# Reordering the first group's weight-tile pipeline: deeper cast and split lead, next group's first tiles folded into the steps, earlier row loads and constant fills

A Trainium2 kernel in raw Bass, reviewed for correctness before it was run.

## The reference

~~~python
import numpy as np
import jax
import jax.numpy as jnp
def _softmax(x, axis=-1):
    return jax.nn.softmax(x, axis=axis)
def _gelu(x):
    return jax.nn.gelu(x, approximate=True)
def _silu(x):
    return jax.nn.silu(x)
def _sigmoid(x):
    return jax.nn.sigmoid(x)
def _layernorm(x, axis=-1, eps=1e-05):
    m = jnp.mean(x, axis=axis, keepdims=True)
    v = jnp.var(x, axis=axis, keepdims=True)
    return (x - m) / jnp.sqrt(v + eps)
def _scatter_add(tgt, idx, src, axis=0):
    return tgt.at[idx].add(src)
def _segment_sum(src, seg, n):
    return jax.ops.segment_sum(src, seg, n)
kernel_name = 'mk_decoder_preln_d1_seqx_r8_ff43dc'
def setup_inputs(seed: int=0):
    np.random.seed(seed)
    _w = jnp.asarray
    def _rec_inputs():
        import jax
        import jax.numpy as jnp
        _rk = jax.random.key(seed)
        x = -0.000125 + 0.9999 * jax.random.normal(jax.random.fold_in(_rk, 1), (2, 256, 512), jnp.float32)
        _lenS = 256 - jax.random.randint(jax.random.fold_in(_rk, 7), (2,), 0, max(1, 256 // 4) + 1, jnp.int32)
        _lenS2 = 512 - jax.random.randint(jax.random.fold_in(_rk, 8), (2,), 0, max(1, 512 // 4) + 1, jnp.int32)
        _ctx_4096P = jax.random.normal(jax.random.fold_in(_rk, 11), (2, 16, 512), jnp.float32)
        _ctx_4096c = jax.random.dirichlet(jax.random.fold_in(_rk, 511), 0.3 * jnp.ones((16,), jnp.float32), (2, 512))
        _ctx_4096t = jnp.einsum('bsk,bkd->bsd', _ctx_4096c, _ctx_4096P)
        _ctx_4096t = _ctx_4096t * jax.lax.rsqrt(jnp.mean(jnp.square(_ctx_4096t)) + 1e-12) * 0.953939
        ctx_4096 = -5.72187e-05 + 0.999849 * (_ctx_4096t + 0.3 * jax.random.normal(jax.random.fold_in(_rk, 611), (2, 512, 512), jnp.float32))
        return (x, ctx_4096)
    x, ctx_4096 = _rec_inputs()
    def _L0_attn_setup():
        import jax, jax.numpy as jnp
        import numpy as np
        H_M, P_M, G_M, N_M, K_CONV, CHUNK = (128, 64, 8, 128, 4, 128)
        D_MODEL = 512
        D_INNER = H_M * P_M
        CONV_DIM = D_INNER + 2 * G_M * N_M
        PROJ_DIM = D_INNER + CONV_DIM + H_M
        EPS = 1e-05
        def segsum(x):
            l = x.shape[-1]
            xe = jnp.broadcast_to(x[..., None], x.shape + (l,))
            m1 = jnp.tril(jnp.ones((l, l), dtype=bool), -1)
            s = jnp.cumsum(jnp.where(m1, xe, 0.0), axis=-2)
            m2 = jnp.tril(jnp.ones((l, l), dtype=bool), 0)
            return jnp.where(m2, s, -jnp.inf)
        def causal_conv(x, w, bconv):
            k = w.shape[1]
            s = x.shape[1]
            xp = jnp.pad(x, ((0, 0), (k - 1, 0), (0, 0)))
            y = sum((xp[:, i:i + s, :] * w[:, i] for i in range(k)))
            return y + bconv
        key = jax.random.key(seed)
        ks = jax.random.split(key, 8)
        B_, S = (1, 256)
        sc = 0.02
        return {'x': jax.random.normal(ks[0], (B_, S, D_MODEL), dtype=jnp.float32), 'norm_w': jnp.ones((D_MODEL,), dtype=jnp.float32), 'in_proj_w': jax.random.normal(ks[1], (PROJ_DIM, D_MODEL), dtype=jnp.float32) * sc, 'conv_w': jax.random.normal(ks[2], (CONV_DIM, K_CONV), dtype=jnp.float32) * 0.2, 'conv_b': jnp.zeros((CONV_DIM,), dtype=jnp.float32), 'dt_bias': jax.random.uniform(ks[3], (H_M,), dtype=jnp.float32) * 0.1, 'A_log': jnp.log(1.0 + 15.0 * jax.random.uniform(ks[4], (H_M,), dtype=jnp.float32)), 'Dp': jnp.ones((H_M,), dtype=jnp.float32), 'gnorm_w': jnp.ones((D_INNER,), dtype=jnp.float32), 'out_proj_w': jax.random.normal(ks[5], (D_MODEL, D_INNER), dtype=jnp.float32) * sc}
    _L0_attn_all = _L0_attn_setup()
    _L0_attn_in = {k: v for k, v in _L0_attn_all.items() if k in ('norm_w', 'in_proj_w', 'conv_w', 'conv_b', 'dt_bias', 'A_log', 'Dp', 'gnorm_w', 'out_proj_w')}
    del _L0_attn_all
    def _L0_xattn_setup():
        import jax, jax.numpy as jnp
        import numpy as np
        QMIN = 0.0
        QMAX = 255.0
        def fake_quant(x, scale, zp):
            s = scale.reshape(())
            z = zp.reshape(())
            q = jnp.clip(jnp.round(x / s + z), QMIN, QMAX)
            return (q - z) * s
        key = jax.random.key(seed)
        k1, k2 = jax.random.split(key)
        B, M, K, N = (4, 256, 512, 512)
        x1 = jax.random.normal(k1, (B, M, K), dtype=jnp.float32)
        x2 = jax.random.normal(k2, (B, K, N), dtype=jnp.float32)
        x1_scale = jnp.full((1,), 8.0 / 255.0, dtype=jnp.float32)
        x1_zp = jnp.full((1,), 128.0, dtype=jnp.float32)
        x2_scale = jnp.full((1,), 8.0 / 255.0, dtype=jnp.float32)
        x2_zp = jnp.full((1,), 128.0, dtype=jnp.float32)
        return {'x1': x1, 'x2': x2, 'x1_scale': x1_scale, 'x1_zp': x1_zp, 'x2_scale': x2_scale, 'x2_zp': x2_zp}
    _L0_xattn_all = _L0_xattn_setup()
    _L0_xattn_in = {k: v for k, v in _L0_xattn_all.items() if k in ('x1_scale', 'x1_zp', 'x2_scale', 'x2_zp')}
    del _L0_xattn_all
    def _L0_ffn_setup():
        import jax, jax.numpy as jnp
        import numpy as np
        B, L, H, Dh, M = (4, 256, 16, 32, 128)
        D = H * Dh
        key = jax.random.key(seed)
        kx, ku, kd, kp = jax.random.split(key, 4)
        x = jax.random.normal(kx, (B, L, D), dtype=jnp.float32)
        up = jax.random.normal(ku, (H, Dh, M), dtype=jnp.float32)
        down = jax.random.normal(kd, (H, M, Dh), dtype=jnp.float32)
        perm = jax.random.permutation(kp, D)
        return {'x': x, 'up': up, 'down': down, 'perm': perm}
    _L0_ffn_all = _L0_ffn_setup()
    _L0_ffn_in = {k: v for k, v in _L0_ffn_all.items() if k in ('up', 'down', 'perm')}
    del _L0_ffn_all
    return {'x': x, 'ctx_4096': ctx_4096, 'L0_attn_norm_w': _L0_attn_in['norm_w'], 'L0_attn_in_proj_w': _L0_attn_in['in_proj_w'], 'L0_attn_conv_w': _L0_attn_in['conv_w'], 'L0_attn_conv_b': _L0_attn_in['conv_b'], 'L0_attn_dt_bias': _L0_attn_in['dt_bias'], 'L0_attn_A_log': _L0_attn_in['A_log'], 'L0_attn_Dp': _L0_attn_in['Dp'], 'L0_attn_gnorm_w': _L0_attn_in['gnorm_w'], 'L0_attn_out_proj_w': _L0_attn_in['out_proj_w'], 'L0_xattn_x1_scale': _L0_xattn_in['x1_scale'], 'L0_xattn_x1_zp': _L0_xattn_in['x1_zp'], 'L0_xattn_x2_scale': _L0_xattn_in['x2_scale'], 'L0_xattn_x2_zp': _L0_xattn_in['x2_zp'], 'L0_ffn_up': _L0_ffn_in['up'], 'L0_ffn_down': _L0_ffn_in['down'], 'L0_ffn_perm': _L0_ffn_in['perm']}
def reference(x, ctx_4096, L0_attn_norm_w, L0_attn_in_proj_w, L0_attn_conv_w, L0_attn_conv_b, L0_attn_dt_bias, L0_attn_A_log, L0_attn_Dp, L0_attn_gnorm_w, L0_attn_out_proj_w, L0_xattn_x1_scale, L0_xattn_x1_zp, L0_xattn_x2_scale, L0_xattn_x2_zp, L0_ffn_up, L0_ffn_down, L0_ffn_perm):
    import jax
    import jax.numpy as jnp
    def _L0_attn_ref(x, norm_w, in_proj_w, conv_w, conv_b, dt_bias, A_log, Dp, gnorm_w, out_proj_w):
        import jax, jax.numpy as jnp
        import numpy as np
        H_M, P_M, G_M, N_M, K_CONV, CHUNK = (128, 64, 8, 128, 4, 128)
        D_MODEL = 512
        D_INNER = H_M * P_M
        CONV_DIM = D_INNER + 2 * G_M * N_M
        PROJ_DIM = D_INNER + CONV_DIM + H_M
        EPS = 1e-05
        def segsum(x):
            l = x.shape[-1]
            xe = jnp.broadcast_to(x[..., None], x.shape + (l,))
            m1 = jnp.tril(jnp.ones((l, l), dtype=bool), -1)
            s = jnp.cumsum(jnp.where(m1, xe, 0.0), axis=-2)
            m2 = jnp.tril(jnp.ones((l, l), dtype=bool), 0)
            return jnp.where(m2, s, -jnp.inf)
        def causal_conv(x, w, bconv):
            k = w.shape[1]
            s = x.shape[1]
            xp = jnp.pad(x, ((0, 0), (k - 1, 0), (0, 0)))
            y = sum((xp[:, i:i + s, :] * w[:, i] for i in range(k)))
            return y + bconv
        b, s, _ = x.shape
        residual = x
        h = x * jax.lax.rsqrt(jnp.mean(x * x, axis=-1, keepdims=True) + EPS) * norm_w
        proj = jnp.einsum('bsd,od->bso', h, in_proj_w)
        gate = proj[..., :D_INNER]
        hBC = proj[..., D_INNER:D_INNER + CONV_DIM]
        dt = proj[..., D_INNER + CONV_DIM:]
        hBC = jax.nn.silu(causal_conv(hBC, conv_w, conv_b))
        hid = hBC[..., :D_INNER].reshape(b, s, H_M, P_M)
        B = hBC[..., D_INNER:D_INNER + G_M * N_M].reshape(b, s, G_M, N_M)
        C = hBC[..., D_INNER + G_M * N_M:].reshape(b, s, G_M, N_M)
        dt = jax.nn.softplus(dt + dt_bias)
        A = -jnp.exp(A_log)
        pad = -s % CHUNK
        D_res = Dp[None, None, :, None] * hid
        hid_dt = hid * dt[..., None]
        A_full = A[None, None, :] * dt
        def padseq(t):
            return jnp.pad(t, [(0, 0), (0, pad)] + [(0, 0)] * (t.ndim - 2))
        hid_dt, A_full, Bp, Cp = (padseq(hid_dt), padseq(A_full), padseq(B), padseq(C))
        S = s + pad
        c, l = (S // CHUNK, CHUNK)
        hc = hid_dt.reshape(b, c, l, H_M, P_M)
        Ac = A_full.reshape(b, c, l, H_M).transpose(0, 3, 1, 2)
        rep = H_M // G_M
        Bh = jnp.repeat(Bp.reshape(b, c, l, G_M, N_M), rep, axis=3)
        Ch = jnp.repeat(Cp.reshape(b, c, l, G_M, N_M), rep, axis=3)
        A_cs = jnp.cumsum(Ac, axis=-1)
        L = jnp.exp(segsum(Ac))
        M = jnp.einsum('bcihn,bcjhn->bcijh', Ch, Bh) * jnp.transpose(L, (0, 2, 3, 4, 1))
        Y_diag = jnp.einsum('bcijh,bcjhp->bcihp', M, hc)
        decay_states = jnp.exp(A_cs[..., -1:] - A_cs)
        states = jnp.einsum('bclhn,bhcl,bclhp->bchpn', Bh, decay_states, hc)
        A_last = jnp.pad(A_cs[..., -1], ((0, 0), (0, 0), (1, 0)))
        decay_chunk = jnp.exp(segsum(A_last))
        states_cat = jnp.concatenate([jnp.zeros_like(states[:, :1]), states], axis=1)
        prev_states = jnp.einsum('bhij,bjhpn->bihpn', decay_chunk, states_cat)[:, :-1]
        Y_off = jnp.einsum('bclhn,bchpn,bhcl->bclhp', Ch, prev_states, jnp.exp(A_cs))
        y = (Y_diag + Y_off).reshape(b, S, H_M, P_M)[:, :s] + D_res
        y = y.reshape(b, s, D_INNER)
        yg = y * jax.nn.silu(gate)
        gsz = D_INNER // G_M
        ygr = yg.reshape(b, s, G_M, gsz)
        ygr = ygr * jax.lax.rsqrt(jnp.mean(ygr * ygr, axis=-1, keepdims=True) + EPS)
        y = ygr.reshape(b, s, D_INNER) * gnorm_w
        out = jnp.einsum('bsd,od->bso', y, out_proj_w)
        return residual + out
    def _L0_xattn_ref(x1, x2, x1_scale, x1_zp, x2_scale, x2_zp):
        import jax, jax.numpy as jnp
        import numpy as np
        QMIN = 0.0
        QMAX = 255.0
        def fake_quant(x, scale, zp):
            s = scale.reshape(())
            z = zp.reshape(())
            q = jnp.clip(jnp.round(x / s + z), QMIN, QMAX)
            return (q - z) * s
        q1 = fake_quant(x1, x1_scale, x1_zp)
        q2 = fake_quant(x2, x2_scale, x2_zp)
        return jnp.matmul(q1, q2)
    def _L0_ffn_ref(x, up, down, perm):
        import jax, jax.numpy as jnp
        import numpy as np
        B, L, H, Dh, M = (4, 256, 16, 32, 128)
        D = H * Dh
        b, l, Dm = x.shape
        h, d = (up.shape[0], up.shape[1])
        unperm = jnp.argsort(perm)
        t = x.reshape(b * l, Dm)
        t = t[:, perm]
        t = t.reshape(b * l, h, d)
        t = jnp.einsum('bhd,hdm->bhm', t, up)
        t = jax.nn.gelu(t, approximate=False)
        t = jnp.einsum('bhm,hmd->bhd', t, down)
        t = t.reshape(b * l, h * d)
        t = t[:, unperm]
        out = t.reshape(b, l, Dm)
        return out
    x = x + _L0_attn_ref(_layernorm(x, axis=-1), L0_attn_norm_w, L0_attn_in_proj_w, L0_attn_conv_w, L0_attn_conv_b, L0_attn_dt_bias, L0_attn_A_log, L0_attn_Dp, L0_attn_gnorm_w, L0_attn_out_proj_w)
    x = x + _L0_xattn_ref(_layernorm(x, axis=-1), ctx_4096, L0_xattn_x1_scale, L0_xattn_x1_zp, L0_xattn_x2_scale, L0_xattn_x2_zp)
    x = x + _L0_ffn_ref(_layernorm(x, axis=-1), L0_ffn_up, L0_ffn_down, L0_ffn_perm)
    return x
_drawn_inputs = setup_inputs
def setup_inputs(seed=0):
    import zlib
    import numpy as np
    out = dict(_drawn_inputs(seed))
    spreads = {'L0_attn_norm_w': (1.0, 0.2),
     'L0_attn_conv_b': (0.0, 0.1),
     'L0_attn_Dp': (1.0, 0.2),
     'L0_attn_gnorm_w': (1.0, 0.2)}
    factors = {}
    for name, (base, spread) in spreads.items():
        noise = np.random.default_rng([zlib.crc32(name.encode()), seed]).standard_normal(out[name].shape)
        drawn = base * np.exp(spread * noise) if base else spread * noise
        out[name] = jnp.asarray(drawn.astype(out[name].dtype))
    for name, factor in factors.items():
        out[name] = (out[name] * factor).astype(out[name].dtype)
    return out
~~~

## The kernel before

This version passed the check below.

Parts that the change does not touch are left out, as marked.

~~~python
from contextlib import ExitStack
import concourse.bass as bass
from concourse import mybir
F32 = mybir.dt.float32
F32R = mybir.dt.float32r
BF16 = mybir.dt.bfloat16
I32 = mybir.dt.int32
ALU = mybir.AluOpType
ACT = mybir.ActivationFunctionType
AX_X = mybir.AxisListType.X
P = 128
BATCH, SEQ, D = 2, 256, 512
TOK = BATCH * SEQ
TT = TOK // P
DK = D // P
GROUPS, HEADS, HD = 8, 128, 64
GH = HEADS // GROUPS
INNER = HEADS * HD
GC = INNER // GROUPS
CT = GC // P
NIN = 2 + 2 * CT
NCONV = 2 + CT
TAPS = 4
PAR = TAPS + 1
EPS = 1e-5
W_RING, RAW_RING = 6, 3
WO_RING, RAWO_RING = 4, 2
CTX = 512
CUT = -1e30
FH, FD, FM = 16, 32, 128
MAGIC = 1.5 * 2.0 ** 23
def since(base, i, ring):
    return base + max(i + 1 - ring, 0)
def wait(eng, sem, value):
    if isinstance(value, int) and value <= 0:
        return
    eng.wait_ge(sem, value)
def decoder_layer(nc, x, ctx_in, w_in, w_dt, w_out, conv_par, norm_w, dt_bias, a_log, d_skip,
                  gnorm, quant, up, down, perm, perm_by_part, out):
    acs_dram = nc.dram_tensor("acs_parts", [3, HEADS, TOK], BF16, kind="Internal").ap()
    with ExitStack() as ctx:
        def sb(name, shape, dt=F32):
            return ctx.enter_context(nc.sbuf_tensor(name, shape, dt))
        def psum(name, shape):
            return ctx.enter_context(nc.psum_tensor(name, shape, F32))
        def sem(name):
            return ctx.enter_context(nc.semaphore(name))
        res = sb("res", [P, TT, D])
        h_hi = sb("h_hi", [P, DK, TOK], F32R)
        h_lo = sb("h_lo", [P, DK, TOK], F32R)
        raw = sb("raw", [P, RAW_RING, DK * P])
        w_hi = sb("w_hi", [P, W_RING, DK * P], F32R)
        w_lo = sb("w_lo", [P, W_RING, DK * P], F32R)
        rawo = sb("rawo", [P, RAWO_RING, D])
        wo_hi = sb("wo_hi", [P, WO_RING, D], F32R)
# ... lines 56 to 70 left out
        sqsum = sb("sqsum", [P, TOK])
        mov = sb("mov", [P, 4, TOK], BF16)
        sta = sb("sta", [P, 4, TOK], BF16)
        cut = sb("cut", [P, 2 * BATCH, P], BF16)
        ident_b = sb("ident_b", [P, P], BF16)
# ... lines 76 to 121 left out
        s_rows = sem("rows_loaded")
        s_df = sem("diff_ready")
        s_exp = sem("exp_done")
        s_m = sem("decay_ready")
# ... lines 126 to 147 left out
        s_nlo = sem("normed_lo")
        s_u = sem("layernormed")
        s_res = sem("residual_started")
        s_dt = sem("dt_projected")
        s_dtv = sem("dt_vector")
        s_dta = sem("dt_scalar")
        s_dtt = sem("dt_turned")
        s_dtT = sem("dt_kept")
        s_skip = sem("skip_spread")
        s_rows1 = sem("rows_of_ones")
        s_vt = sem("vector_tap")
        s_pa = sem("prologue_scalar")
        s_pp = sem("prologue_gpsimd")
        s_acs = sem("acs_stored")
        s_ctx = sem("context_loaded")
        s_ffw = sem("ffn_loaded")
# ... lines 164 to 178 left out
        r1, r2, one_row, sp_r = z[:, 0, :], z[:, 1, :], sq[:, :], sqsum[:, :]
        parts = gate[:, 6:8, :].bitcast(BF16).rearrange("p a n -> p (a n)")[:, 0:3 * TOK].rearrange(
            "p (r n) -> p r n", r=3)
        wdt_raw = rawo[:, 0, :]
        dt_slot = WO_RING - 1
        ctx_raw = gate[:, :, :].rearrange("p a n -> p (a n)").rearrange("p (b k n) -> p b k n", b=BATCH, k=DK)
        q2 = hdt[:, 0:2, :].rearrange("p a n -> p (a n)").bitcast(BF16).rearrange(
            "p (b k n) -> p b k n", b=BATCH, k=DK)
        e1 = hdt[:, 2:4, :].rearrange("p a (b n) -> p (a b) n", b=2)
        q1 = eA[:, 0, :, :].rearrange("p a n -> p (a n)").bitcast(BF16).rearrange("p (t d) -> p t d", t=TT)
        q1T = eA[:, 1, :, :].rearrange("p a n -> p (a n)").bitcast(BF16).rearrange("p (k n) -> p k n", k=DK)
        ones_bf = eB[:, 0, 0, :].bitcast(BF16)[:, 0:P]
        ident_bf = eB[:, 0, 1, :].bitcast(BF16)[:, 0:P]
        perm_row_i = z[:, 0, :].bitcast(I32)
        perm_row = z[:, 1, :]
        iota_row = th[:, 0, :]
        perm_col_i = gth[:, 0:DK].bitcast(I32)
        perm_col = gth[:, DK:2 * DK]
        dcol = gth[:, 2 * DK:3 * DK]
        take = w_hi[:, 0:DK, :]
        put = w_lo[:, 0:DK, :]
        up_sb = bc[:, 0, :].rearrange("p (a m) -> p a m", a=DK)
        down_sb = bc[:, 1, :].rearrange("p (h d) -> p h d", h=FH)
        fT = hdt[:, 0:2, :].rearrange("p a (b n) -> p (a b) n", b=2)
        gel = [hid, gate]
        def turned_bank(k):
            return (ps_df if k < 2 else ps_o)[:, k % 2, :]
        def first_tiles(n, ahead):
            if isinstance(n, int) and n < 2:
                return (ahead, 4) if n == 0 else (4, 4)
            return (0, 4)
        def bank_in(n, i):
            if isinstance(n, int) and n == 0 and i % 4 >= 2:
                return ps_o[:, i % 2, :]
            return ps_in[:, i % 2, :]
        loops = GROUPS
        last_m = GROUPS - 1
        block = ctx.enter_context(nc.Block())
        @block.sync
        def _(sp):
            for t in range(TT):
                sp.dma_start(res[:, t, :], x[t * P:(t + 1) * P, :]).then_inc(s_x[t], 16)
            loads = [(nw[:, :], norm_w), (hcol[:, 0:1], dt_bias), (hcol[:, 1:2], a_log), (d2[:, :], d_skip),
                     (gn_in[:, :], gnorm), (convp[:, :, :], conv_par),
                     (qs[:, :], quant.partition_broadcast(P))]
            for dst, src in loads:
                sp.dma_start(dst, src).then_inc(s_par, 16)
            sp.dma_start(wdt_raw, w_dt).then_inc(s_wdt, 16)
            def rows(g):
                for q in range(4):
                    src = acs_dram[:, bass.ds(g * GH + 4 * q, 4), :]
                    sp.dma_start(mov[32 * q:32 * q + 3, :, :], src).then_inc(s_rows, 16)
                    sp.dma_start(sta[32 * q + 3:32 * q + 6, :, :], src).then_inc(s_rows, 16)
            def load_in(n, i):
                wait(sp, s_lo, since(NIN * n, i, RAW_RING))
                sp.dma_start(raw[:, i % RAW_RING, :], w_in[bass.ds(n, 1), i, :, :]
                             .rearrange("a p c -> (a p) c")).then_inc(s_raw[i % RAW_RING], 16)
            def load_out(m, q):
                wait(sp, s_olo, since(CT * m, q, RAWO_RING))
                sp.dma_start(rawo[:, q % RAWO_RING, :], w_out[bass.ds(m, 1), q, :, :]
                             .rearrange("a p c -> (a p) c")).then_inc(s_rawo[q % RAWO_RING], 16)
            def iteration(n, do_in, do_ssd):
                m = n - 1
                for i in range(NIN):
                    if do_in:
                        load_in(n, i)
                    if do_ssd and i >= 13 and i % 2:
                        load_out(m, (i - 13) // 2)
                    if not do_ssd and i == 13:
                        sp.wait_ge(s_dtv, 4)
                        sp.dma_start(acs_dram.rearrange("r h t -> h r t"), parts).then_inc(s_acs, 16)
                if do_in:
                    if do_ssd:
                        sp.wait_ge(s_df, 3 * CT * m + 3 * CT)
                    else:
                        sp.wait_ge(s_acs, 16)
                        sp.wait_ge(s_rows1, 2)
                    rows(n)
                if do_ssd:
                    for q in range(3, CT):
                        load_out(m, q)
            iteration(0, True, False)
            iteration(1, True, True)
            with sp.Fori(2, loops) as n:
                iteration(n, True, True)
            iteration(loops, False, True)
            sp.wait_ge(s_z, CT * loops)
            sp.dma_start(ctx_raw, ctx_in.rearrange("b (k p) n -> p b k n", p=P)).then_inc(s_ctx, 16)
            sp.wait_ge(s_zlo, CT * loops)
            sp.wait_ge(s_sq, CT * loops)
            sp.wait_ge(s_gate, CT * loops)
            sp.wait_ge(s_t, (CT + 2) * loops)
            sp.dma_start(up_sb, up).then_inc(s_ffw, 16)
            sp.dma_start(down_sb, down).then_inc(s_ffw, 16)
            sp.dma_start(perm_row_i, perm.partition_broadcast(P)).then_inc(s_ffw, 16)
            sp.dma_start(perm_col_i, perm_by_part).then_inc(s_ffw, 16)
            for t in range(TT):
                sp.wait_ge(s_store, t + 1)
                sp.dma_start(out[t * P:(t + 1) * P, :], res[:, t, :]).then_inc(s_out, 16)
            sp.wait_ge(s_out, 16 * TT)
        @block.gpsimd
        def _(pool):
            pool.memset(ident[:, :], 0.0).then_inc(s_pp, 1)
            pool.memset(half[:, :, :], -0.5).then_inc(s_pp, 1)
            pool.memset(cut[:, :, :], 0.0).then_inc(s_pp, 1)
            pool.memset(sel[:, :], 1.0).then_inc(s_pp, 1)
            pool.wait_ge(s_pp, 4)
            pool.affine_select(out=ident[:, :], in_=ident[:, :], compare_op=ALU.not_equal, fill=1.0, base=0,
                               pattern=[[-1, P]], channel_multiplier=1).then_inc(s_pp, 1)
            pool.affine_select(out=cut[:, :, :], in_=cut[:, :, :], compare_op=ALU.is_ge, fill=CUT, base=0,
                               pattern=[[0, 2 * BATCH], [1, P]], channel_multiplier=-1).then_inc(s_pp, 1)
            pool.affine_select(out=sel[:, :], in_=sel[:, :], compare_op=ALU.is_ge, fill=0.0, base=0,
                               pattern=[[1, P]], channel_multiplier=-HD).then_inc(s_pp, 1)
            pool.wait_ge(s_pp, 7)
            pool.affine_select(out=sel[:, :], in_=sel[:, :], compare_op=ALU.is_ge, fill=0.0, base=HD - 1,
                               pattern=[[-1, P]], channel_multiplier=HD).then_inc(s_pp, 1)
            pool.wait_ge(s_var, 2)
            pool.tensor_tensor(rstds[:, :, :], rstds[:, :, :], half[:, :, :], ALU.pow).then_inc(s_rst, 1)
            def split_in(n, i):
                pool.wait_ge(s_hi, NIN * n + i + 1)
                wait(pool, s_in, since(NIN * n, i, W_RING))
                pool.tensor_tensor(w_lo[:, i % W_RING, :], raw[:, i % RAW_RING, :],
                                   w_hi[:, i % W_RING, :].bitcast(F32), ALU.subtract).then_inc(s_lo, 1)
            def split_out(m, q):
                pool.wait_ge(s_ohi, CT * m + q + 1)
                wait(pool, s_ou, since(CT * m, q, WO_RING))
                pool.tensor_tensor(wo_lo[:, q % WO_RING, :], rawo[:, q % RAWO_RING, :],
                                   wo_hi[:, q % WO_RING, :].bitcast(F32), ALU.subtract).then_inc(s_olo, 1)
            def iteration(n, do_in, do_ssd):
                m = n - 1
                if do_in:
                    for i in range(*first_tiles(n, 0)):
                        split_in(n, i)
                        if not do_ssd and i == 0:
                            pool.wait_ge(s_pa, 2)
                            pool.tensor_tensor(wo_lo[:, dt_slot, :], wdt_raw, wo_hi[:, dt_slot, :].bitcast(F32),
                                               ALU.subtract).then_inc(s_pp, 1)
                for t in range(CT):
                    if do_in:
                        for i in (4 + 2 * t, 5 + 2 * t):
                            if i < NIN:
                                split_in(n, i)
                    if not do_ssd and t in (0, 1):
                        pool.memset((sta if t else mov)[:, :, :], 1.0 if t else -1.0).then_inc(s_rows1, 1)
                    if not do_ssd and 2 <= t < 2 + TT:
                        pool.wait_ge(s_u, t - 1)
                        pool.tensor_tensor(res[:, t - 2, :], res[:, t - 2, :], u[:, t - 2, :], ALU.add)\
                            .then_inc(s_res, 1)
                    if do_ssd:
                        if t:
                            pool.wait_ge(s_sq, CT * m + t + 1)
                            if t > 1:
                                pool.wait_ge(s_sqs, (CT - 1) * m + t - 1)
                            pool.tensor_tensor(sqsum[:, :], sqsum[:, :], sq[:, :], ALU.add).then_inc(s_sqs, 1)
                        if t >= 4:
                            split_out(m, t - 4)
                if not do_ssd:
                    for i in range(4):
                        split_in(n + 1, i)
                if do_ssd:
                    split_out(m, 4)
                    split_out(m, 5)
                    pool.wait_ge(s_ms, m + 1)
                    pool.tensor_tensor(rgrp[:, :], ssum[:, :], half[:, 0, :], ALU.pow).then_inc(s_r, 1)
                    split_out(m, 6)
                    split_out(m, 7)
            iteration(0, True, False)
            iteration(1, True, True)
            with pool.Fori(2, loops) as n:
                iteration(n, True, True)
            iteration(loops, False, True)
            pool.wait_ge(s_conv, NCONV * loops)
            pool.iota(iota_row, [[1, D]], base=0, channel_multiplier=0,
                      allow_small_or_imprecise_dtypes=True).then_inc(s_ep, 1)
            pool.wait_ge(s_gate, CT * loops)
            pool.iota(dcol, [[P, DK]], base=0, channel_multiplier=1,
                      allow_small_or_imprecise_dtypes=True).then_inc(s_ep, 1)
            for k in range(2):
                pool.wait_ge(s_ev, 1 + 2 * k)
                pool.tensor_tensor(rstd[:, :], rstd[:, :], half[:, 0, :], ALU.pow).then_inc(s_ep, 1)
        @block.scalar
        def _(act):
            def cast_in(n, i):
                act.wait_ge(s_raw[i % RAW_RING], (NIN // RAW_RING * 16) * n + 16 * (i // RAW_RING + 1))
                wait(act, s_in, since(NIN * n, i, W_RING))
                act.activation(w_hi[:, i % W_RING, :], raw[:, i % RAW_RING, :], ACT.Copy).then_inc(s_hi, 1)
            def cast_out(m, q):
                act.wait_ge(s_rawo[q % RAWO_RING], (CT // RAWO_RING * 16) * m + 16 * (q // RAWO_RING + 1))
                wait(act, s_ou, since(CT * m, q, WO_RING))
                act.activation(wo_hi[:, q % WO_RING, :], rawo[:, q % RAWO_RING, :], ACT.Copy).then_inc(s_ohi, 1)
            def conv_dst(c):
                return bc[:, c, :] if c < 2 else hid[:, c - 2, :]
            def tap0(n, c, do_ssd):
                i = c if c < 2 else 2 * c - 1
                act.wait_ge(s_in, NIN * n + i + 1)
                if c == 0:
                    act.wait_ge(s_cur, 2 * n + 1)
                if c < 2:
                    wait(act, s_t, (CT + 2) * n)
                elif do_ssd:
                    act.wait_ge(s_z1, CT * (n - 1) + c - 1)
                act.activation(conv_dst(c), bank_in(n, i), ACT.Identity, scale=curc[:, c * PAR + 3:c * PAR + 4],
                               bias=curc[:, c * PAR + 4:c * PAR + 5]).then_inc(s_tap0, 1)
            def conv_tanh(n, c):
                act.wait_ge(s_taps, NCONV * n + c + 1)
                wait(act, s_conv, since(NCONV * n, c, 2))
                act.activation(th[:, c % 2, :], conv_dst(c), ACT.Tanh, scale=0.5).then_inc(s_cth, 1)
            def gate_tanh(n, t):
                act.wait_ge(s_in, NIN * n + 3 + 2 * t)
                wait(act, s_gate, CT * n + t)
                act.activation(gth[:, :], bank_in(n, 2 + 2 * t), ACT.Tanh, scale=0.5).then_inc(s_gth, 1)
            def exps(m, t, banks):
                for k in banks:
                    act.wait_ge(s_df, 3 * CT * m + 3 * t + k + 1)
                    if k == 0:
                        if isinstance(m, int) and m == 0 and t == 0:
                            act.wait_ge(s_res, TT)
                        wait(act, s_y, since(CT * m, t, 2))
                    dst = eA[:, t % 2, k, :] if k < 2 else eB[:, t % 2, :, :].rearrange("p a n -> p (a n)")
                    act.activation(dst, ps_df[:, (3 * t + k) % 2, :], ACT.Exp).then_inc(s_exp, 1)
            def iteration(n, do_in, do_ssd):
                m = n - 1
                if do_in:
                    for i in range(*first_tiles(n, 2)):
                        cast_in(n, i)
                    tap0(n, 0, do_ssd)
                    if not do_ssd:
                        dt_exp()
                    tap0(n, 1, do_ssd)
                    conv_tanh(n, 0)
                    conv_tanh(n, 1)
                    if not do_ssd:
                        dt_log()
                for t in range(CT):
                    if do_in:
                        if t:
                            tap0(n, t + 1, do_ssd)
                    if do_ssd and t + 1 < CT:
                        exps(m, t + 1, (0, 1))
                    if not do_ssd:
                        gate_tanh(n, t)
                    if do_in and t:
                        conv_tanh(n, t + 1)
                    if do_ssd:
                        act.wait_ge(s_z, CT * m + t + 1)
                        wait(act, s_ou, CT * m)
                        act.activation(z_hi[:, t, :], z[:, t % 2, :], ACT.Copy,
                                       scale=curs[:, CT + t:CT + t + 1]).then_inc(s_zhi, 1)
                        if t == 0:
                            wait(act, s_ss, m)
                        else:
                            wait(act, s_sqs, (CT - 1) * m + t - 1)
                        act.activation(sqsum[:, :] if t == 0 else sq[:, :], z[:, t % 2, :],
                                       ACT.Square).then_inc(s_sq, 1)
                        if t + 1 < CT:
                            exps(m, t + 1, (2,))
                    if do_in:
                        if do_ssd:
                            gate_tanh(n, t)
                        for i in (4 + 2 * t, 5 + 2 * t):
                            if i < NIN:
                                cast_in(n, i)
                    if do_ssd and t >= 4:
                        cast_out(m, t - 4)
                if do_in:
                    tap0(n, CT + 1, do_ssd)
                    conv_tanh(n, CT + 1)
                    if not do_ssd:
                        for i in range(4):
                            cast_in(n + 1, i)
                if do_ssd:
                    cast_out(m, 4)
                    cast_out(m, 5)
                if do_in:
                    exps(n, 0, (0, 1))
                if do_ssd:
                    cast_out(m, 6)
                    cast_out(m, 7)
                if do_in:
                    exps(n, 0, (2,))
            def dt_exp():
                act.wait_ge(s_dtv, 1)
                act.activation(sp_e, sp_a, ACT.Exp, scale=-1.0).then_inc(s_dta, 1)
            def dt_log():
                act.wait_ge(s_dtv, 2)
                act.activation(sp_l, sp_w, ACT.Ln).then_inc(s_dta, 1)
                act.preload_act_table(ACT.Exp)
                act.wait_ge(s_dta, 2)
                act.activation(sp_r, sp_l, ACT.Exp, scale=-1.0).then_inc(s_dta, 1)
            act.wait_ge(s_par, 16 * 7)
            act.activation(hcol[:, 2:3], hcol[:, 1:2], ACT.Exp).then_inc(s_pa, 1)
            cast_in(0, 0)
            act.wait_ge(s_nT, TT)
            for k in range(DK):
                act.activation(h_hi[:, k, :], turned_bank(k), ACT.Copy, scale=nw[:, k:k + 1]).then_inc(s_nhi, 1)
            act.wait_ge(s_wdt, 16)
            act.activation(wo_hi[:, dt_slot, :], wdt_raw, ACT.Copy).then_inc(s_pa, 1)
            cast_in(0, 1)
            iteration(0, True, False)
            iteration(1, True, True)
# ... lines 479 to 485 left out
        def _(dve):
# ... lines 487 to 491 left out
            for t in range(TT):
                dve.wait_ge(s_x[t], 16)
                dve.bn_stats(stats[:, t, :], res[:, t, :]).then_inc(s_v, 1)
            for t in range(TT):
                dve.wait_ge(s_v, t + 1)
                dve.bn_aggr(mv[:, t, :], stats[:, t, :]).then_inc(s_v, 1)
            chain[0] = 2 * TT
            dve.wait_ge(s_v, 2 * TT)
            dve.tensor_scalar(rstds[:, 0, :], mv[:, :, 1], EPS, None, ALU.add).then_inc(s_var, 1)
            dve.wait_ge(s_var, 1)
            dve.scalar_tensor_tensor(rstds[:, 1, :], rstds[:, 0, :], EPS, mv[:, :, 1], ALU.mult, ALU.add)\
               .then_inc(s_var, 1)
            dve.wait_ge(s_rst, 1)
            for t in range(TT):
                dve.tensor_scalar(v[:, t, :], res[:, t, :], mv[:, t, 0:1], rstds[:, 1, t:t + 1],
                                  ALU.subtract, ALU.mult).then_inc(s_nt, 1)
            dve.memset(ones[:, :], 1.0)
# ... lines 509 to 516 left out
            def dt_abs():
                dve.wait_ge(s_dt, 1)
                step(dve.tensor_scalar(sp_v, ps_y[:, :], hcol[:, 0:1], None, ALU.add))
                dve.scalar_tensor_tensor(sp_a, sp_v, -1.0, sp_v, ALU.mult, ALU.max).then_inc(s_dtv, 1)
            def dt_w():
                dve.wait_ge(s_dta, 1)
                dve.tensor_scalar(sp_w, sp_e, 1.0, None, ALU.add).then_inc(s_dtv, 1)
                dve.wait_ge(s_dtv, 2)
                step(dve.tensor_scalar(sp_a, sp_w, -1.0, None, ALU.add))
                step(dve.tensor_tensor(sp_c, sp_e, sp_a, ALU.subtract))
            def dt_sum():
                dve.wait_ge(s_dta, 3)
                step(dve.tensor_tensor(sp_c, sp_c, sp_r, ALU.mult))
                step(dve.tensor_tensor(sp_c, sp_c, sp_l, ALU.add))
                dve.scalar_tensor_tensor(dt_h, sp_v, 0.0, sp_c, ALU.max, ALU.add).then_inc(s_dtv, 1)
                dve.wait_ge(s_dtv, 3)
                step(dve.tensor_scalar(r1, dt_h, hcol[:, 2:3], -1.0, ALU.mult, ALU.mult))
            def dt_keep():
# ... lines 535 to 540 left out
            def running_sums():
                for b in range(BATCH):
                    seq = slice(b * SEQ, (b + 1) * SEQ)
                    step(dve.tensor_tensor_scan(acs[:, seq], one_row[:, seq], r1[:, seq], 0.0, ALU.mult, ALU.add))
                step(dve.tensor_copy(parts[:, 0, :], acs))
            def other_parts():
                step(dve.tensor_tensor(r1, acs, parts[:, 0, :], ALU.subtract))
                step(dve.tensor_copy(parts[:, 1, :], r1))
                step(dve.tensor_tensor(r2, r1, parts[:, 1, :], ALU.subtract))
                dve.tensor_copy(parts[:, 2, :], r2).then_inc(s_dtv, 1)
            def layernormed():
                for t in range(TT):
                    dve.tensor_scalar(u[:, t, :], res[:, t, :], mv[:, t, 0:1], rstds[:, 0, t:t + 1],
                                      ALU.subtract, ALU.mult).then_inc(s_u, 1)
                dve.tensor_scalar(skipgn[:, :, CT:2 * CT], gn_in[:, :].rearrange("p (g t) -> p g t", g=GROUPS),
                                  0.5, None, ALU.mult).then_inc(s_v, 1)
# ... lines 557 to 560 left out
            def conv_dst(c):
                return bc[:, c, :] if c < 2 else hid[:, c - 2, :]
            def taps(n, c):
                i = c if c < 2 else 2 * c - 1
                dve.wait_ge(s_tap0, NCONV * n + c + 1)
                y = conv_dst(c).rearrange("p (b s) -> p b s", b=BATCH)
                src = bank_in(n, i).rearrange("p (b s) -> p b s", b=BATCH)
                for a in range(1, TAPS):
                    last = dve.scalar_tensor_tensor(y[:, :, a:], src[:, :, 0:SEQ - a],
                                                    curc[:, c * PAR + 3 - a:c * PAR + 4 - a], y[:, :, a:],
                                                    ALU.mult, ALU.add)
                    if a < TAPS - 1:
                        last.then_inc(s_vt, 1)
                        dve.wait_ge(s_vt, (TAPS - 2) * (NCONV * n + c) + a)
                last.then_inc(s_taps, 1)
            def conv_silu(n, c):
                dve.wait_ge(s_cth, NCONV * n + c + 1)
                dve.scalar_tensor_tensor(conv_dst(c), th[:, c % 2, :], 1.0, conv_dst(c), ALU.add, ALU.mult)\
                   .then_inc(s_conv, 1)
            def gated(n, t):
                dve.wait_ge(s_gth, CT * n + t + 1)
                if isinstance(n, int) and n == 0 and t == 6:
                    dve.wait_ge(s_acs, 16)
                dve.scalar_tensor_tensor(gate[:, t, :], gth[:, :], 1.0, bank_in(n, 2 + 2 * t), ALU.add, ALU.mult)\
                   .then_inc(s_gate, 1)
            def turned(n, t):
# ... lines 587 to 611 left out
            def iteration(n, do_in, do_ssd):
# ... lines 613 to 623 left out
                if do_in:
                    dve.wait_ge(s_cur, 2 * n + (2 if do_ssd else 1))
                    taps(n, 0)
                    if not do_ssd:
                        dt_abs()
                    taps(n, 1)
                    conv_silu(n, 0)
                    conv_silu(n, 1)
                    if not do_ssd:
                        dt_w()
                if do_ssd:
                    dve.wait_ge(s_curs, m + 1)
                for t in range(CT):
                    if do_in and t:
                        taps(n, t + 1)
                    if do_ssd:
                        dve.wait_ge(s_y, CT * m + t + 1)
                        wait(dve, s_sq, since(CT * m, t, 2))
                        dve.scalar_tensor_tensor(z[:, t % 2, :], hid[:, t, :], curs[:, t:t + 1], ps_y[:, :],
                                                 ALU.mult, ALU.add).then_inc(s_z1, 1)
                        dve.wait_ge(s_z1, CT * m + t + 1)
                        dve.tensor_tensor(z[:, t % 2, :], z[:, t % 2, :], gate[:, t, :], ALU.mult).then_inc(s_z, 1)
                    if not do_ssd:
                        gated(n, t)
                    if do_in and t:
                        conv_silu(n, t + 1)
                    if do_ssd:
# ... lines 651 to 657 left out
                        if t + 1 < CT:
                            decays_b(m, t + 1)
                    if not do_ssd and t == 1:
                        dt_keep()
                    if do_in:
                        if do_ssd:
                            gated(n, t)
                        if t:
                            turned(n, t - 1)
                    if not do_ssd and t < 4:
                        (dt_sum, running_sums, other_parts, layernormed)[t]()
                if do_in:
                    taps(n, CT + 1)
                    conv_silu(n, CT + 1)
                if do_ssd:
                    dve.wait_ge(s_ss, m + 1)
                    dve.tensor_scalar(ssum[:, :], ps_y[:, 0:TT], 1.0 / (4 * GC), EPS, ALU.mult, ALU.add)\
                       .then_inc(s_ms, 1)
                if do_in:
# ... lines 677 to 680 left out
                if do_ssd:
                    dve.wait_ge(s_r, m + 1)
                    dve.wait_ge(s_oin, m + 1)
                    for t in (2, 3, 0, 1):
                        if t == 0:
                            dve.wait_ge(s_ou, CT * (m + 1))
                        src = ps_in[:, t - 2, :] if t >= 2 else ps_o[:, t, :]
                        dve.scalar_tensor_tensor(res[:, t, :], src, rgrp[:, t:t + 1], res[:, t, :],
                                                 ALU.mult, ALU.add).then_inc(s_ofi if t >= 2 else s_of, 1)
            iteration(0, True, False)
            iteration(1, True, True)
# ... lines 692 to 695 left out
            def layernorm(k):
                for t in range(TT):
                    step(dve.bn_stats(stats[:, t, :], res[:, t, :]))
                    step(dve.bn_aggr(mv[:, t, :], stats[:, t, :]))
                dve.tensor_scalar(rstd[:, :], mv[:, :, 1], EPS, None, ALU.add).then_inc(s_ev, 1)
                dve.wait_ge(s_ep, 3 + k)
                for t in range(TT):
                    last = dve.tensor_scalar(e1[:, t, :], res[:, t, :], mv[:, t, 0:1], rstd[:, t:t + 1],
                                             ALU.subtract, ALU.mult)
                    step(last) if t < TT - 1 or k == 0 else last.then_inc(s_ev, 1)
            def quantise(dst, src, s):
                step(dve.tensor_scalar(src, src, qd[:, s:s + 1], qs[:, 2 * s + 1:2 * s + 2], ALU.mult, ALU.add))
                step(dve.tensor_scalar(src, src, 0.0, 255.0, ALU.max, ALU.min))
                return dve.tensor_scalar(dst, src, MAGIC, -(MAGIC + 128.0), ALU.add, ALU.add)
            for s in range(2):
                step(dve.reciprocal(qd[:, s:s + 1], qs[:, 2 * s:2 * s + 1]))
                step(dve.tensor_scalar(qd[:, 2 + s:3 + s], qs[:, 2 * s + 1:2 * s + 2], -128.0, None, ALU.add))
            step(dve.tensor_tensor(qd[:, 4:5], qs[:, 0:1], qs[:, 2:3], ALU.mult))
            step(dve.scalar_tensor_tensor(qd[:, 5:6], qd[:, 2:3], -1.0, qd[:, 4:5], ALU.mult, ALU.mult))
# ... lines 715 to 726 left out
            for t in range(TT):
                step(dve.tensor_scalar(res[:, t, :], res[:, t, :], rowq[:, t:t + 1], None, ALU.add))
            for k in range(DK):
                dve.wait_ge(s_et, k + 1)
                dve.tensor_copy(q1T[:, k, :], (ps_t if k % 2 else ps_y)[:, :].bitcast(BF16)[:, 0:TOK])\
                   .then_inc(s_evq, 1)
            for t in range(TT):
                if t == 0:
                    dve.wait_ge(s_et, DK + 1)
                step(dve.scalar_tensor_tensor(res[:, t, :], ps_df[:, t // 2, :], qd[:, 5:6], res[:, t, :],
                                              ALU.mult, ALU.add))
                dve.wait_ge(s_et, DK + 2 + t)
                src = ps_in[:, t - 2, :] if t >= 2 else ps_o[:, t, :]
                step(dve.scalar_tensor_tensor(res[:, t, :], src, qd[:, 4:5], res[:, t, :], ALU.mult, ALU.add))
            dve.wait_ge(s_ffw, 64)
            layernorm(1)
# ... lines 743 to 760 left out
            for t in range(TT):
                dve.wait_ge(s_ft, 3 * DK + t + 1)
                dve.tensor_tensor(res[:, t, :], res[:, t, :], ps_df[:, t % 2, :], ALU.add).then_inc(s_store, 1)
        @block.tensor
        def _(pe):
            def split3(dst, lhs, rhs, first, last):
                (lh, ll), (rh, rl) = lhs, rhs
                pe.matmul(dst, lh, rh, start=first, stop=False)
                pe.matmul(dst, lh, rl, start=False, stop=False)
                return pe.matmul(dst, ll, rh, start=False, stop=last)
            pe.wait_ge(s_pp, 5)
            for t in range(TT):
# ... lines 773 to 786 left out
            def dt_turn():
                pe.wait_ge(s_dtv, 3)
                for t in range(TT):
                    last = pe.transpose(ps_t[:, t * P:(t + 1) * P], dt_h[:, t * P:(t + 1) * P], ident[:, :])
                last.then_inc(s_dtt, 1)
            def project(n, i, do_ssd):
                pe.wait_ge(s_lo, NIN * n + i + 1)
                ring = 4 if isinstance(n, int) and n == 0 else 2
                if i < ring:
                    if i % 2:
                        wait(pe, s_taps, NCONV * n)
                    else:
                        wait(pe, s_gate, CT * n)
                elif i % 2 or i == ring:
                    wait(pe, s_taps, NCONV * n + (i - ring + 3) // 2)
                else:
                    wait(pe, s_gate, CT * n + (i - ring) // 2)
                if do_ssd and i == 0:
# ... lines 805 to 834 left out
            def diffs(m, t, banks):
                if t == 0:
                    pe.wait_ge(s_rows, 16 * 8 * (m + 1))
                for k in banks:
# ... lines 839 to 853 left out
                    last = pe.matmul(blocks, ident_b[:, :], cut[:, 0:count, :], start=False, stop=True,
                                     skip_group_check=True)
                    last.then_inc(s_df, 1)
            def outputs(m, t):
                pe.wait_ge(s_m, CT * m + t + 1)
# ... lines 859 to 1014 left out
_INS = ["x", "ctx", "w_in", "w_dt", "w_out", "conv_par", "norm_w", "dt_bias", "a_log", "d_skip", "gnorm",
        "quant", "up", "down", "perm", "perm_by_part"]
def lay_out(np, i):
    w = np.asarray(i["L0_attn_in_proj_w"])
    bcn = GROUPS * P
    def tiles(rows):
        r = rows.reshape(-1, P, DK, P)
        return r.transpose(0, 3, 2, 1)
# ... lines 1023 to 1051 left out
def kernel(**inputs):
# ... lines 1053 to 1058 left out
    for name in _INS:
        a = np.ascontiguousarray(laid[name])
        arrays[f"in_{name}"] = a
        args.append(nc.dram_tensor(f"in_{name}", a.shape, mybir.dt.from_np(a.dtype), kind="ExternalInput").ap())
    args.append(nc.dram_tensor("out_x", (TOK, D), F32, kind="ExternalOutput").ap())
# ... lines 1064 to 1067 left out
~~~

## The change

The prologue pass, which projects group 0 and has no state-space work to overlap, should keep the six-slot weight ring full. Casts and splits now run six tiles ahead, and the first four tiles of group 1 follow as indices 18 to 21 in the same step loop instead of in a tail after it. The sync engine issues those loads in one run, with the store of the cumulative-sum parts after tile 12 and the row loads after tile 15. On gpsimd, the `mov`/`sta` fills move to the start, where the engine is waiting for statistics, and the residual adds move to the last four steps.

~~~diff
--- before.py
+++ after.py
@@ -202,12 +202,16 @@
         fT = hdt[:, 0:2, :].rearrange("p a (b n) -> p (a b) n", b=2)
         gel = [hid, gate]
         def turned_bank(k):
             return (ps_df if k < 2 else ps_o)[:, k % 2, :]
-        def first_tiles(n, ahead):
+        def first_tiles(n):
             if isinstance(n, int) and n < 2:
-                return (ahead, 4) if n == 0 else (4, 4)
-            return (0, 4)
+                return range(W_RING) if n == 0 else range(0)
+            return range(4)
+        def step_tiles(n, t):
+            if isinstance(n, int) and n == 0:
+                return range(W_RING + 2 * t, W_RING + 2 * t + 2)
+            return range(4 + 2 * t, min(4 + 2 * t + 2, NIN))
         def bank_in(n, i):
             if isinstance(n, int) and n == 0 and i % 4 >= 2:
                 return ps_o[:, i % 2, :]
             return ps_in[:, i % 2, :]
@@ -238,22 +242,26 @@
                 sp.dma_start(rawo[:, q % RAWO_RING, :], w_out[bass.ds(m, 1), q, :, :]
                              .rearrange("a p c -> (a p) c")).then_inc(s_rawo[q % RAWO_RING], 16)
             def iteration(n, do_in, do_ssd):
                 m = n - 1
+                if not do_ssd:
+                    for i in range(NIN + 4):
+                        load_in(n + i // NIN, i % NIN)
+                        if i == 12:
+                            sp.wait_ge(s_dtv, 4)
+                            sp.dma_start(acs_dram.rearrange("r h t -> h r t"), parts).then_inc(s_acs, 16)
+                        if i == 15:
+                            sp.wait_ge(s_acs, 16)
+                            sp.wait_ge(s_rows1, 2)
+                            rows(n)
+                    return
                 for i in range(NIN):
-                    if do_in:
+                    if do_in and not (isinstance(n, int) and n == 1 and i < 4):
                         load_in(n, i)
-                    if do_ssd and i >= 13 and i % 2:
+                    if i >= 13 and i % 2:
                         load_out(m, (i - 13) // 2)
-                    if not do_ssd and i == 13:
-                        sp.wait_ge(s_dtv, 4)
-                        sp.dma_start(acs_dram.rearrange("r h t -> h r t"), parts).then_inc(s_acs, 16)
-                if do_in:
-                    if do_ssd:
-                        sp.wait_ge(s_df, 3 * CT * m + 3 * CT)
-                    else:
-                        sp.wait_ge(s_acs, 16)
-                        sp.wait_ge(s_rows1, 2)
+                if do_in:
+                    sp.wait_ge(s_df, 3 * CT * m + 3 * CT)
                     rows(n)
                 if do_ssd:
                     for q in range(3, CT):
                         load_out(m, q)
@@ -291,8 +299,10 @@
                                pattern=[[1, P]], channel_multiplier=-HD).then_inc(s_pp, 1)
             pool.wait_ge(s_pp, 7)
             pool.affine_select(out=sel[:, :], in_=sel[:, :], compare_op=ALU.is_ge, fill=0.0, base=HD - 1,
                                pattern=[[-1, P]], channel_multiplier=HD).then_inc(s_pp, 1)
+            pool.memset(mov[:, :, :], -1.0).then_inc(s_rows1, 1)
+            pool.memset(sta[:, :, :], 1.0).then_inc(s_rows1, 1)
             pool.wait_ge(s_var, 2)
             pool.tensor_tensor(rstds[:, :, :], rstds[:, :, :], half[:, :, :], ALU.pow).then_inc(s_rst, 1)
             def split_in(n, i):
                 pool.wait_ge(s_hi, NIN * n + i + 1)
@@ -306,24 +316,22 @@
                                    wo_hi[:, q % WO_RING, :].bitcast(F32), ALU.subtract).then_inc(s_olo, 1)
             def iteration(n, do_in, do_ssd):
                 m = n - 1
                 if do_in:
-                    for i in range(*first_tiles(n, 0)):
+                    for i in first_tiles(n):
                         split_in(n, i)
                         if not do_ssd and i == 0:
                             pool.wait_ge(s_pa, 2)
                             pool.tensor_tensor(wo_lo[:, dt_slot, :], wdt_raw, wo_hi[:, dt_slot, :].bitcast(F32),
                                                ALU.subtract).then_inc(s_pp, 1)
                 for t in range(CT):
                     if do_in:
-                        for i in (4 + 2 * t, 5 + 2 * t):
-                            if i < NIN:
-                                split_in(n, i)
-                    if not do_ssd and t in (0, 1):
-                        pool.memset((sta if t else mov)[:, :, :], 1.0 if t else -1.0).then_inc(s_rows1, 1)
-                    if not do_ssd and 2 <= t < 2 + TT:
-                        pool.wait_ge(s_u, t - 1)
-                        pool.tensor_tensor(res[:, t - 2, :], res[:, t - 2, :], u[:, t - 2, :], ALU.add)\
+                        for i in step_tiles(n, t):
+                            split_in(n, i)
+                    if not do_ssd and t >= CT - TT:
+                        k = t - (CT - TT)
+                        pool.wait_ge(s_u, k + 1)
+                        pool.tensor_tensor(res[:, k, :], res[:, k, :], u[:, k, :], ALU.add)\
                             .then_inc(s_res, 1)
                     if do_ssd:
                         if t:
                             pool.wait_ge(s_sq, CT * m + t + 1)
@@ -331,11 +339,8 @@
                                 pool.wait_ge(s_sqs, (CT - 1) * m + t - 1)
                             pool.tensor_tensor(sqsum[:, :], sqsum[:, :], sq[:, :], ALU.add).then_inc(s_sqs, 1)
                         if t >= 4:
                             split_out(m, t - 4)
-                if not do_ssd:
-                    for i in range(4):
-                        split_in(n + 1, i)
                 if do_ssd:
                     split_out(m, 4)
                     split_out(m, 5)
                     pool.wait_ge(s_ms, m + 1)
@@ -398,10 +403,11 @@
                     act.activation(dst, ps_df[:, (3 * t + k) % 2, :], ACT.Exp).then_inc(s_exp, 1)
             def iteration(n, do_in, do_ssd):
                 m = n - 1
                 if do_in:
-                    for i in range(*first_tiles(n, 2)):
-                        cast_in(n, i)
+                    for i in first_tiles(n):
+                        if do_ssd or i >= 2:
+                            cast_in(n, i)
                     tap0(n, 0, do_ssd)
                     if not do_ssd:
                         dt_exp()
                     tap0(n, 1, do_ssd)
@@ -434,19 +440,15 @@
                             exps(m, t + 1, (2,))
                     if do_in:
                         if do_ssd:
                             gate_tanh(n, t)
-                        for i in (4 + 2 * t, 5 + 2 * t):
-                            if i < NIN:
-                                cast_in(n, i)
+                        for i in step_tiles(n, t):
+                            cast_in(n, i)
                     if do_ssd and t >= 4:
                         cast_out(m, t - 4)
                 if do_in:
                     tap0(n, CT + 1, do_ssd)
                     conv_tanh(n, CT + 1)
-                    if not do_ssd:
-                        for i in range(4):
-                            cast_in(n + 1, i)
                 if do_ssd:
                     cast_out(m, 4)
                     cast_out(m, 5)
                 if do_in:
~~~

## The check

The check is the build for the chip, then a run in the instruction-level simulator with its race detector on. The run must end, and the outputs must be finite and agree with the reference within bounds. The ways it can end:

A. it passes
B. a data race: two accesses to the same memory (SBUF, PSUM or DRAM) that nothing orders, a PSUM bank conflict among them
C. a semaphore race: a wait that different increments can meet, or an increment or clear that is not ordered with a wait and can change what the wait sees
D. deadlock or hang: instructions wait on each other for ever, whether the build finds the cycle, the simulator stops, or the run times out
E. NaN or inf turns up in an output or on the way
F. wrong values: finite, but they differ from the reference by more than the check allows
G. a read of memory that was never written or still holds another tile's data, or an access out of bounds
H. the build refuses the kernel: no space, an operand or instruction that the hardware rules do not allow, or a check of the builder such as low-precision accumulation
I. the chip stops the program with an error

## The review, before the run

Constants: `CT`=8, `NIN`=18, `W_RING`=6, `RAW_RING`=3, `TT`=4.

**Tile coverage.** In group 0, scalar casts 0 and 1 before the pass, then 2..5 from `first_tiles(0)`. Step t adds 6+2t and 7+2t, so t=7 ends at 21. Gpsimd splits 0..5, then the same pairs. For n=1 `first_tiles` is empty and `step_tiles` gives 4..17, with t=7 empty. Loop trips give 0..3, then 4..17. Sync loads 22 tiles and skips `i < 4` when n is 1. Nothing is doubled or missed.

**Indices 18..21 with n=0.** 18 is a multiple of 6 and of 3, so slots `i % W_RING` and `i % RAW_RING` equal those of (1, 0..3). The cast of 18 waits `s_raw[0]` >= 16*(6+1) = 112, the same as 96+16 for (1,0). The cast of 21 waits 128, the eighth load on that semaphore. `split_in(0,18)` waits `s_hi` >= 19.

**Weight ring reuse.** Tile 18 takes slot 0 from tile 12 and waits `s_in` >= 13. Project 12 itself waited `s_lo` >= 13, so the gpsimd read of that `w_hi` slot is also ordered. Tile 21 waits 16. This is looser than the old wait of 18, but exact.

**Raw ring.** Load i waits `s_lo` >= i-2. Loads (1,0..2) wait 18 and (1,3) waits 19, which is conservative. Each split follows its cast through `s_hi`, so both readers are finished and no two loads on one `s_raw` semaphore overlap.

**Scalar stalls.** Step t casts need `s_in` >= 2t+2, and `gate_tanh(0,t)` has already waited for 2t+3. The early casts 3..5 need splits 0..2. Split 1 follows gpsimd's `s_pa` >= 2, which the scalar engine meets before `iteration(0, ...)`. No cycle.

**Sync stalls.** Load 12 needs split 9, from step 1. Then `sp.wait_ge(s_dtv, 4)` needs the vector engine's `other_parts` in step 2. That step needs gate 2 (tile 6) and conv 3 (tile 5). In the old order, casts 10 and 11 came after a vector tap later than `other_parts`, so whatever TensorE does there needs at most tile 9. Thirteen loads are enough. `s_acs` and `s_rows1` at i=15 depend on nothing later. `gated` still waits `s_acs` before it overwrites gate slot 6.

**Gpsimd stalls.** At t=4 it splits 14 and 15, then waits `s_u` >= 1 from vector step 3, which needs none of tiles 16 to 21. Loads (1,0..2) need split 17 at t=5. The last add comes at t=7 after split 21. `act.wait_ge(s_res, TT)` comes after cast 21 on the scalar engine, so it closes no loop.

**Residual and `u`.** Each add waits its own `s_u`. The first exponent write waits all four `s_res`, which fits `u` lying in `eA`. The vector update of `res` in the next pass follows `s_r`, a later gpsimd operation. Safe.

**`mov`/`sta`.** The values are unchanged and `rows(n)` still waits `s_rows1` >= 2. The fills increment `s_rows1`, so `s_pp` counts do not move. This is the least trusted place: the scratch aliases are out of view. If a softplus row lived in `sta`, an early fill would be overwritten. The old `mov` fill was already unordered against `dt_sum`, so `mov` cannot hold those rows. Several fp32 buffers are idle there, so a bf16 host is unlikely.

**DRAM parts.** The write completes (`s_acs` 16) before `rows` reads.

**Signature.** `first_tiles` loses an argument. Both visible callers are updated. The printed TensorE code has a `do_ssd and i == 0` case in `project` and does not call the helper.

**Numerics, PSUM banks, shapes.** Arithmetic and the `project` bank waits are unchanged.

A 86%, B 4%, C 1%, D 4%, E 0.5%, F 2%, G 0.5%, H 1.5%, I 0.5%.

Forecast: A

## The result

The version passed the check.

## Which parts matter

Each of these was run through the same check:

- the change without its part at lines 242 to 295 (from `for i in range(NIN):`) of the kernel before: deadlocked ("DeadlockException: Deadlock detected! / simulate(): machine quiescent with 17 timeline(s) still parked — deadlock: /   core 0 I-101: parked on SemWait { wait: SyncWait { sync_type: semaphore, id: 159, ant_name: Some("rows_of_ones"), wait_mode: sem_ge_imm, wait_value: Some(2), wait_reg: None }, receive_overhead_ns: 0 }")
- the change without its part at lines 318 to 337 (from `for i in (4 + 2 * t, 5 + 2 * t):`) of the kernel before: failed with a data race ("RaceCondition: Single-core race (core 0) / WRITE(w_lo) without proper synchronization with prior op WRITE(w_lo) which is Pool instruction #22, but this WRITE is only synchronized with Pool instructions through #20. / Prior Instruction I-482 :  PL TensorTensor wait:S[w_hi_done]>=5 out=[dt.float32r@w_lo_set+2048:[[3072, 128], [1, 512]]] in=[dt.float32@raw_set+512:[[1536, 128], [1, 512]], dt.float32@w_hi_set+2048:[[3072, 128], [1, 512]]] op=AluOpType.subtract  update:S[w_lo_done]++1")

## Why

**Tile lists on three engines.** The change holds because sync, scalar and gpsimd produce the same 22 tile numbers for group 0.
- `first_tiles(0)` gives 0 to 5. `step_tiles` gives 6+2t and 7+2t, which ends at 21 for t=7.
- Scalar skips 0 and 1 in `iteration(0, ...)` with `if do_ssd or i >= 2`, because it cast them before.
- For n=1, `first_tiles` is empty and sync skips `i < 4`, since indices 18 to 21 of group 0 already cover (1, 0..3).

**What a mismatch does.** In the second run the old gpsimd step body stands beside the new `first_tiles`. Gpsimd splits 0 to 5, then step 0 splits 4 and 5 again. The repeat of tile 4 writes slot 4 of `w_lo`. Its `wait(pool, s_in, since(NIN * n, i, W_RING))` has value 0 and emits nothing, and its wait on `s_hi` >= 5 is already met.

The tool names that conflict: the prior write has `w_hi_done` >= 5 and offset 2048, which is 4 times 512. The limit "through #20" also fits. Split 5 waited for cast 5, cast 5 for load 5, and load 5 for `s_lo` >= 3, which is splits 0 to 2. If each split counts as one instruction, split 2 is #20 and split 4 is #22. Program order on gpsimd did not count as an order.

**Ring reuse in the passing version.** Tile 18 writes slot 0 after tile 12 and waits for `s_in` >= 13. Tile 21 waits for 16. Because 18 is a multiple of 6 and of 3, the slots and the `s_raw` targets equal those of (1, 0..3).

**Constant fills.** The two `pool.memset` lines increment `s_rows1` to 2, and `rows(n)` comes after `sp.wait_ge(s_rows1, 2)`. In the first run the reverted part includes the early fills, while the new step body no longer has any. No increment of that semaphore remains, and sync parks on "rows_of_ones" with value 2. In code order that wait stands before the row loads and before the group 1 loads, so the work behind it stops as well.

This run shows that the wait hangs when neither the old nor the new fills are there to increment the semaphore. It does not test the sync order by itself. The old sync order with the early fills kept was not run; the printed code shows no cycle for it.

**Store after tile 12.** Sync waits `s_dtv` >= 4 before load 13. The fourth increment is in `other_parts`, in vector step 2, after `gated(0, 2)`. That needs scalar's `gate_tanh(0, 2)`, which follows casts 8 and 9 at the end of scalar step 1. Thirteen loads cover this.

Had the wait stood after load 8, load 9 would be behind it. Scalar would stop at cast 9, before `gate_tanh(0, 2)`, and the vector engine would never reach `other_parts`. That is a cycle by reading (not run).

**Residual adds.** The adds sit in gpsimd steps 4 to 7. `act.wait_ge(s_res, TT)` comes after cast 21 in scalar's code, and the last add follows split 21, which waits for that cast and for `s_in` >= 16, as the cast itself did, and waits for `s_u` >= 4 from vector step 3. No loop closes.

**Not settled.** The scalar part and the sync part were not removed alone. The TensorE side of `project` is partly left out, so the pass, not the text, vouches for its order. No run shows whether the new order is faster.

## On a chip

The pass does not show time on a chip, and the change is one of order and lead. The Trainium skill's page "SBUF — State Buffer" says that GpSimd and Vector instructions in 2-port modes, or Vector instructions with two SBUF inputs beside a GpSimd read, block each other, so the gain from moving gpsimd work is open. Nothing shown measures it.

## The review in hindsight

The forecast was right. The deciding step was the count under "Tile coverage": it listed the tiles of scalar, gpsimd and sync separately and closed with "Nothing is doubled or missed". The second run shows what that count guards against, because the repeated split of tile 4 is reported as a race on `w_lo`.

The stall count also stands up. The review derived that `other_parts` needs at most tile 9, which matches casts 8 and 9 standing before `gate_tanh(0, 2)` in scalar's order.

The place given least trust, `mov`/`sta`, turned out clean. There is one small gap. The review said that `rows(n)` still waits `s_rows1` >= 2, but did not write out that the two old increments leave the step body and exactly two remain at the start. The first run shows that with neither pair of increments left the wait is never met.

## What to carry to other kernels

When a change moves the start of a pipeline, write the list of tile numbers for each engine on its own and compare them, because a tile repeated on one engine can write a slot that its ring wait does not protect. In this kernel a ring wait whose value comes out as 0 is not emitted, so on the first trips it gives no protection against such a repeat. When a fill or other one-time step moves, count its increments over both the old and the new place: if none are left, the waiter parks for ever. On engines other than TensorE, do not take program order on one engine as an order between two of its writes to the same memory.
